# A change to a kernel

A Trainium2 kernel in raw Bass. Each change is traced through the code before it is run; then its result is given, and at the end why.

## The inputs

From the reference program:

~~~python
kernel_name = 'mk_hybrid_d2_jaxref_r8_33ad2d'
~~~

The reference program's inputs, by name, type and shape:

~~~text
L0_attn_a_x: float32 [4, 512, 256]
L0_attn_a_Wqkv: float32 [768, 256]
L0_attn_a_b_qkv: float32 [768]
L0_attn_a_Wout: float32 [256, 256]
L0_attn_a_b_out: float32 [256]
L0_ffn_W_q: float32 [256, 128]
L0_ffn_keys: float32 [2, 64, 64]
L0_ffn_down_embed: float32 [512, 256]
L0_ffn_up_embed: float32 [512, 256]
L0_ffn_gate_w: float32 [256, 1024]
L0_ffn_up_w: float32 [256, 1024]
L0_ffn_down_w: float32 [1024, 256]
L1_attn_a_W_q: float32 [256, 256]
L1_attn_a_W_k: float32 [256, 64]
L1_attn_a_W_v: float32 [256, 64]
L1_attn_a_W_o: float32 [256, 256]
L1_attn_b_W_act: float32 [256, 512]
L1_attn_b_W_val: float32 [256, 256]
L1_attn_b_W_rec: float32 [256, 512]
L1_ffn_w_gate: float32 [256, 1024]
L1_ffn_w_up: float32 [256, 1024]
L1_ffn_w_down: float32 [1024, 256]
~~~

## The kernel

This version passes the check below. Parts that the changes do not touch are left out, as marked.

~~~python
from contextlib import ExitStack
import concourse.bass as bass
import numpy as np
from concourse import mybir
F32 = mybir.dt.float32
F32R = mybir.dt.float32r
BF16 = mybir.dt.bfloat16
I32 = mybir.dt.int32
U32 = mybir.dt.uint32
ALU = mybir.AluOpType
ACT = mybir.ActivationFunctionType
AX = mybir.AxisListType.X
P = 128
B = 4
T = 512
NT = T // P
D = 256
DC = D // P
HEADS = 16
HD = D // HEADS
# ... lines 21 to 25 left out
NKEYS = 64
TOPK = 8
# ... lines 28 to 32 left out
        self.eng, self.sem, self.per = eng, sem, per
# ... lines 34 to 37 left out
    def do(self, ins):
        self.n += 1
        return ins.then_inc(self.sem, 1)
# ... lines 41 to 51 left out
class Scope:
    def __init__(self, nc, name, stack, pool=None):
        self.nc, self.name, self.stack, self.pool = nc, name, stack, pool
    def sb(self, name, shape, dt=F32):
        return self.stack.enter_context(self.nc.sbuf_tensor(f"{self.name}_{name}", shape, dt))
    def sem(self, name):
        if self.pool is None:
            return self.stack.enter_context(self.nc.semaphore(f"{self.name}_{name}"))
        self.pool.append(self.nc.alloc_semaphore(name=f"{self.name}_{name}"))
        return self.pool[-1]
class NormBuffers:
    STEPS = 2 * NT + 1 + 3 + 9
# ... lines 64 to 71 left out
        self.half = s.sb("half", [P, tiles], I32)
# ... lines 73 to 85 left out
    for _ in range(3):
# ... lines 87 to 91 left out
        last = dve.tensor_scalar(xn[:, t, :], x[:, 4 * b + t, :], nb.mv[:, first + t, 0:1], nb.y[:, first + t:first + t + 1],
                                 ALU.subtract, ALU.mult)
    return last
def transpose_row(pe, ps, bank, xn, ident):
    for c in range(DC):
        for t in range(NT):
            last = pe.transpose(ps[:, bank + c, t * P:(t + 1) * P], xn[:, t, c * P:(c + 1) * P], ident[:, :])
    return last
class Halves:
    def __init__(self, high, low):
# ... lines 102 to 108 stand in the diff
        nb = NormBuffers(s, B * NT)
        xn = s.sb("xn", [P, 2, NT, D])
        dve_steps = s.sem("dve_steps")
        xn_ready, transposed, xh_ready, xl_ready = s.sem("xn_ready"), s.sem("transposed"), s.sem("xh_ready"), s.sem("xl_ready")
        high_ready, cut_done = s.sem("high_ready"), s.sem("cut_done")
        first_in, all_in = s.sem("first_in"), s.sem("all_in")
        whole = {id(w): s.sb(f"w{k}", w.shape) for k, (w, _) in enumerate([*cut_first, *cut])}
        if queries:
            wq, kb, scores = queries
            qT = s.sb("qT", [P, T])
            q_ready, qt_ready, r_ready, r_free = s.sem("q_ready"), s.sem("qt_ready"), s.sem("r_ready"), s.sem("r_free")
        block = stack.enter_context(nc.Block())
        if cut or cut_first:
            @block.sync
            def _(sp):
                for w, _ in cut_first:
# ... lines 125 to 130 stand in the diff
                for k, (w, parts) in enumerate(cut):
                    if k % 2 == 1:
                        pool.wait_ge(high_ready, len(cut_first) + k + 1)
                        pool.tensor_tensor(parts.low[:], whole[id(w)][:], parts.high[:], ALU.subtract).then_inc(cut_done, 1)
        @block.vector
        def _(dve):
            def low_parts(weights, n, every):
                for k, (w, parts) in enumerate(weights):
                    if k % every == 0:
                        dve.wait_ge(high_ready, n + k + 1)
                        dve.tensor_tensor(parts.low[:], whole[id(w)][:], parts.high[:], ALU.subtract).then_inc(cut_done, 1)
            dve.sem_inc(xl_ready, 2)
            low_parts(cut_first, 0, 1)
            c = Chain(dve, dve_steps, NormBuffers.steps(B * NT))
            def take(b):
                dve.wait_ge(xh_ready, b + 1)
                dve.tensor_tensor(xT.low[:, :, b, :], ps[:, 4 * (b % 2):4 * (b % 2) + DC, :], xT.high[:, :, b, :], ALU.subtract).then_inc(xl_ready, 1)
            c.start(0)
            norm_stats(dve, c, g, 0, nb)
            c.end()
            norm_apply(dve, x, 0, nb, xn[:, 0, :, :]).then_inc(xn_ready, 1)
            for b in range(1, B):
                if b > 1:
                    dve.wait_ge(transposed, b - 1)
                norm_apply(dve, x, b, nb, xn[:, b % 2, :, :], 4 * b).then_inc(xn_ready, 1)
                take(b - 1)
            take(B - 1)
# ... lines 158 to 164 stand in the diff
                pe.wait_ge(cut_done, len(cut_first))
            def transposes(b):
                pe.wait_ge(xn_ready, b + 1)
                pe.wait_ge(xl_ready, b + 1)
                transpose_row(pe, ps, 4 * (b % 2), xn[:, b % 2, :, :], ident).then_inc(transposed, 1)
# ... lines 170 to 219 left out
def sparse_feed_forward(nc, name, g, w_gate, w_up, w_down, cut, out=None):
    x, ps = g["x"], g["ps"]
    with ExitStack() as outer:
        so = Scope(nc, name, outer)
        xT = Halves(so.sb("xh", [P, DC, B, T], F32R), so.sb("xl", [P, DC, B, T], F32R))
        normalise_rows(nc, name + "n", g, xT, cut)
        stack = outer.enter_context(ExitStack())
# ... lines 227 to 233 left out
        cnt = s.sb("count", [P, 4, T], BF16)
# ... lines 235 to 240 left out
        block = stack.enter_context(nc.Block())
        if out is not None:
            @block.sync
            def _(sp):
                with sp.Fori(0, B) as b:
                    sp.wait_ge(x_done, b + 3)
                    sp.sem_inc(sp_waits, 1)
                    sp.dma_start(out[:, bass.ds(4 * b, NT), :], x[:, bass.ds(4 * b, NT), :]).then_inc(stored, 16)
                sp.wait_ge(stored, 16 * B)
# ... lines 250 to 320 left out
        def _(pool):
            pool.sem_inc(low_done, 8)
            with pool.Fori(0, B) as b:
                for j in range(FC):
                    pool.wait_ge(high_done, FC * b + j + 1)
                    pool.tensor_tensor(kept.low[:, j, :], h[:, j, :], kept.high[:, j, :], ALU.subtract).then_inc(low_done, 1)
        @block.vector
        def _(dve):
# ... lines 329 to 384 left out
            select(B - 1, 1, 0)
            select(B - 1, 1, 1)
# ... lines 387 to 400 stand in the diff
        U = NT
        K8 = TOPK
        sg = s.sb("silu", [P, 2, T])
        RING, LAG = 4, 3
        h = s.sb("h", [P, RING, T])
        hc = Halves(s.sb("h_high", [P, RING, T], F32R), s.sb("h_low", [P, RING, T], F32R))
# ... lines 407 to 410 left out
        pair, rest = s.sb("pair", [P, U, K8, K8]), s.sb("rest", [P, U, K8, K8])
# ... lines 412 to 421 left out
        iota, rankw = g["iota"], g["rankw"]
# ... lines 423 to 426 left out
        arg_ready, exp_done, w_ready = s.sem("arg_ready"), s.sem("exp_done"), s.sem("w_ready")
        route_steps = s.sem("route_steps")
        block = stack.enter_context(nc.Block())
# ... lines 430 to 482 left out
        def _(act):
            act.sem_inc(silu_done, 2)
            def high_part(b, j):
                n = NCH * b + j
                act.wait_ge(prod_done, n + 3)
                act.wait_ge(down_done, n + 1)
                act.activation(hc.high[:, j % RING, :], h[:, j % RING, :], ACT.Copy).then_inc(high_done, 1)
            def batch_row(b, exp_at):
                for j in range(NCH):
                    n = NCH * b + j
                    act.wait_ge(gate_ready, n + 1)
                    act.wait_ge(prod_done, n + 1)
                    act.activation(sg[:, j % 2, :], ps[:, 2 * (j % 2), :], ACT.Silu).then_inc(silu_done, 1)
                    if j >= 1:
                        high_part(b, j - 1)
                    if j == exp_at:
                        act.wait_ge(arg_ready, b + 1)
                        act.activation(ex[:, :, :], arg[:, :, :], ACT.Exp).then_inc(exp_done, 1)
                high_part(b, NCH - 1)
            batch_row(0, 4)
            with act.Fori(1, B) as b:
                batch_row(b, 0)
        @block.gpsimd
        def _(pool):
            pool.sem_inc(low_done, RING)
            with pool.Fori(0, B) as b:
                for j in range(NCH):
                    pool.wait_ge(high_done, NCH * b + j + 1)
                    pool.tensor_tensor(hc.low[:, j % RING, :], h[:, j % RING, :], hc.high[:, j % RING, :],
                                       ALU.subtract).then_inc(low_done, 1)
# ... lines 513 to 634 left out
UNIT = 4
DATA = 48
def at_least(eng, sem, n):
    if n > 0:
        eng.wait_ge(sem, n)
class Jobs:
    def __init__(self):
        self.number, self.bank, self.freed_by, self.count, self.before = {}, {}, {}, {}, {}
        self.turns, self.in_bank = {}, {}
    def add(self, job, bank, engine):
        self.number[job] = len(self.number) + 1
        self.bank[job] = bank
        self.turns[engine] = self.turns.get(engine, 0) + 1
# ... lines 648 to 654 stand in the diff
    ROWS1 = DATA + (2 if causal else 0)
    MROW = ROWS1
    ROWS2 = MROW + 1
    UNITS = B * HEADS // UNIT
    PER_B = HEADS // UNIT * NT
# ... lines 660 to 666 stand in the diff
    n_v = KH * HD
    VJ = 2 if causal else 1
    jobs = Jobs()
    early, at = [], [([], []) for _ in range(STEPS + LAG + PVLAG + 7)]
    def projections(b):
        for k, ch in enumerate(CHUNKS):
            parts = ["plain"] if causal else ["plain", "swapped"]
            for m, part in enumerate(parts):
# ... lines 675 to 691 stand in the diff
        for v in range(VJ):
            at[t0 + 10 + v][0].append(("values", b, v))
        if b + 1 < B:
            for c in range(DC):
                at[t0 + PER_B - 2 + c][1].append(("rows", b + 1, c))
# ... lines 697 to 706 left out
    def emptied_by(job):
        kind = job[0]
        if kind in ("rows", "flip", "out") or kind == "project" and (causal or job[3] == "plain"):
            return "dve"
        return "dve" if kind == "values" and causal else "act"
    for k, job in enumerate([j for j in early if j[0] != "high"]):
# ... lines 713 to 715 left out
        for half in both:
# ... lines 717 to 719 left out
    with ExitStack() as stack:
# ... lines 721 to 724 left out
        xT = Halves(s.sb("xh", [P, DC, T], F32R), s.sb("xl", [P, DC, T], F32R))
        names = ["wq", "wk", "wv"] if causal else ["wq", "wq2", "wk", "wk2", "wv"]
        cut = {n: Halves(s.sb(n + "_high", w[n].shape, F32R), s.sb(n + "_low", w[n].shape, F32R)) for n in names}
        part = Halves(s.sb("part_high", [P, NCH, T], F32R), s.sb("part_low", [P, NCH, T], F32R))
        qs, ks = s.sb("qs", [P, 2, HEADS // 2, T], F32R), s.sb("ks", [P, 2, KT, T], F32R)
        ones = s.sb("ones", [HEADS, T], F32R)
        if causal:
            bias = Halves(s.sb("bias_high", [HEADS, T], F32R), s.sb("bias_low", [HEADS, T], F32R))
        else:
            qk, rot = s.sb("qk", [P, NCH, T]), s.sb("rot", [P, 2, T])
        va = s.sb("va", [P, 2, NT, KH, SLOT])
        negm = s.sb("negm", [P, 2, 16])
        mT = s.sb("mT", [16, 2, P], F32R)
        pr = s.sb("probs", [P, RING, UNIT, T])
# ... lines 739 to 743 left out
        stats_ready, xn_ready, w_high, w_low = s.sem("stats_ready"), s.sem("xn_ready"), s.sem("w_high"), s.sem("w_low")
        filled, const_ready, const_loaded = s.sem("filled"), s.sem("const_ready"), s.sem("const_loaded")
        ready, free = s.sem("ready"), {"dve": s.sem("free_dve"), "act": s.sem("free_act")}
        xh_ready, high_ready, low_ready = s.sem("xh_ready"), s.sem("high_ready"), s.sem("low_ready")
        rotated, turned = s.sem("rotated"), s.sem("turned")
        stack_loaded, m_loaded = [s.sem("stack_loaded0"), s.sem("stack_loaded1")], s.sem("m_loaded")
# ... lines 750 to 760 stand in the diff
            return T - kt * P if causal else T
        def key_tile(hd):
            return (hd % KH) // 2
        @block.sync
        def _(sp):
            def stacks(b, k):
                ch = CHUNKS[k]
                if b >= 2:
                    done = PER_B * (b - 2) + PER_B // 2 * (int(ch[1]) + 1)
                    sp.wait_ge(s_ready, 4 * (done if causal or ch[0] == "q" else PER_B * (b - 1)))
                if causal:
                    sp.wait_ge(free["dve"], jobs.count[("project", b, ch, "plain")])
                else:
                    sp.wait_ge(low_ready, NCH * b + k + 1)
                dst = qs if ch[0] == "q" else ks
# ... lines 776 to 778 left out
                for r, src in enumerate(parts):
                    for e in range(2):
                        sp.dma_start(dst[64 * e + 16 * r:64 * e + 16 * r + 16, b % 2, first:first + n, :].bitcast(F32),
                                     src[half * e:half * (e + 1), k, :].bitcast(F32)).then_inc(stack_loaded[int(ch[1])], 16)
            def maxima(u):
                b, grp = u // 4, u % 4
                sp.wait_ge(free["act"], jobs.count[("maxima", u)])
                for e in range(2):
                    row = 64 * e + MROW
                    sp.dma_start(qs[row:row + 1, b % 2, 2 * grp:2 * grp + 2, :].bitcast(F32),
                                 mT[8 * e:8 * e + 8, u % 2, :].bitcast(F32)).then_inc(m_loaded, 16)
            def ones_rows(dst, r0, n):
                tiles = KT if dst is ks else HEADS // 2
                for e in range(2):
# ... lines 793 to 798 stand in the diff
                ones_rows(qs, DATA, 2)
                sp.wait_ge(const_ready, 2)
                for r, src in enumerate((bias.high, bias.low)):
                    for e in range(2):
                        for buf in range(2):
                            row = 64 * e + DATA + r
                            sp.dma_start(ks[row:row + 1, buf, :, :].bitcast(F32),
                                         src[8 * e:8 * e + 8, :].bitcast(F32)).then_inc(const_loaded, 16)
# ... lines 807 to 817 left out
                maxima(4 * b + 2)
                maxima(4 * b + 3)
# ... lines 820 to 825 stand in the diff
                prev = jobs.before[job]
                if prev is not None:
                    pe.wait_ge(free[jobs.freed_by[prev]], jobs.count[prev])
                return ps[:, jobs.bank[job], :]
            def rows(b, c):
# ... lines 831 to 835 left out
            def wait_rows(b):
                job = ("rows", b, DC - 1)
                pe.wait_ge(free["dve"], jobs.count[job])
            def project(b, ch, kind):
# ... lines 840 to 850 left out
            def values(b, v):
# ... lines 852 to 855 left out
                for m in range(per):
                    t = per * v + m
                    for c in range(DC):
                        for k, (xp, wp) in enumerate(products(xT, cut["wv"])):
# ... lines 860 to 899 stand in the diff
                    pe.wait_ge(free[jobs.freed_by[job]], jobs.count[job])
                for j in range(UNIT):
                    hd = UNIT * (u % 4) + j
                    last = pe.matmul(ps[SLOT * j:SLOT * (j + 1), CTX, T - width2(kt):T], va[:, b % 2, kt, hd % KH, :],
                                     pr[:, s3 % RING, j, 0:width2(kt)], start=kt == 0, stop=kt == NT - 1,
                                     skip_group_check=True)
# ... lines 906 to 912 stand in the diff
                pe.wait_ge(ctx_out, u + 1)
                for t in range(NT):
                    last = pe.transpose(bank[:, t * P:(t + 1) * P], ctxs[:, t * P:(t + 1) * P], ident[:, :])
                last.then_inc(ready, 1)
            def merge(b, c):
                bank = take_bank(("merge", b, c))
                pe.wait_ge(free["dve"], jobs.count[("flip", 4 * b + 2 * c + 1)])
# ... lines 920 to 922 left out
            def out(b, half):
                bank = take_bank(("out", b, half))
                pe.wait_ge(free["act"], jobs.count[("merge", b, 1)])
# ... lines 926 to 931 left out
            def do(job):
                kind, *a = job
                if kind == "rows":
                    rows(*a)
                elif kind == "project":
                    project(*a)
                elif kind == "values":
                    values(*a)
                elif kind == "maxima":
                    maxima(*a)
                elif kind == "flip":
                    flip(*a)
                elif kind == "merge":
# ... lines 945 to 953 stand in the diff
            pe.wait_ge(filled, 3)
            for t, (middle, end) in enumerate(at):
                s1, s2, s3 = t, t - LAG, t - LAG - PVLAG
                if s1 < STEPS and s1 % (PER_B // 2) == 0:
                    half = s1 % PER_B // (PER_B // 2)
# ... lines 959 to 974 stand in the diff
                    context(s3)
                for job in end:
                    do(job)
        @block.scalar
        def _(act):
            def rows(b, c):
                act.wait_ge(ready, jobs.number[("rows", b, c)])
                if b > 0 and c == 0:
                    job = ("values", b - 1, VJ - 1)
                    act.wait_ge(ready, jobs.number[job])
                act.activation(xT.high[:, c, :], ps[:, jobs.bank[("rows", b, c)], :], ACT.Copy).then_inc(xh_ready, 1)
            def project(b, ch, kind):
                job, k, n = ("project", b, ch, kind), CHUNKS.index(ch), rows_of[ch]
                if causal:
                    stacked(act, b)
                    act.wait_ge(ready, jobs.number[job])
                    act.activation(part.high[0:n, k, :], ps[0:n, jobs.bank[job], :], ACT.Identity,
                                   bias=w["bqk"][0:n, k:k + 1]).then_inc(high_ready, 1)
# ... lines 993 to 996 left out
            def high(b, ch):
# ... lines 998 to 1019 left out
            def merge(b, c):
# ... lines 1021 to 1023 left out
                act.activation(ctxT[:, c, :], ps[:, MISC, :], ACT.Copy).then_inc(free["act"], 1)
            def do(job):
                kind, *a = job
                if kind == "rows":
                    rows(*a)
                elif kind == "project":
                    project(*a)
                elif kind == "high":
                    high(*a)
                elif kind == "values":
                    values(*a)
                elif kind == "maxima":
                    maxima(*a)
                elif kind == "context":
# ... lines 1038 to 1076 stand in the diff
            def low(b, ch):
                k, n = CHUNKS.index(ch), rows_of[ch]
                stacked(pool, b)
                pool.wait_ge(high_ready, NCH * b + k + 1)
                pool.tensor_tensor(part.low[0:n, k, :], qk[0:n, k, :], part.high[0:n, k, :], ALU.subtract).then_inc(low_ready, 1)
            def normalise(b):
                pool.wait_ge(stats_ready, 1)
                pool.wait_ge(ready, jobs.number[("rows", b - 1, DC - 1)])
# ... lines 1085 to 1089 left out
            def add_bias(b):
                xb = x[:, 4 * b:4 * b + NT, :]
                pool.wait_ge(xn_ready, b + 1)
                pool.tensor_tensor(xb, xb, w["bo"][:, :].unsqueeze(1).broadcast_to([P, NT, D]), ALU.add).then_inc(biased, 1)
# ... lines 1094 to 1101 stand in the diff
                add_bias(1)
            for t, both in enumerate(at):
                for half in both:
                    for job in half:
                        if not causal and job[0] == "project" and job[3] == "swapped":
# ... lines 1107 to 1114 left out
        def _(dve):
# ... lines 1116 to 1120 left out
            def rows(b, c):
# ... lines 1122 to 1124 left out
            def project(b, ch, kind):
                job, k, n = ("project", b, ch, kind), CHUNKS.index(ch), rows_of[ch]
                if causal:
                    dve.wait_ge(high_ready, NCH * b + k + 1)
                    dve.scalar_tensor_tensor(part.low[0:n, k, :], ps[0:n, jobs.bank[job], :], w["bqk"][0:n, k:k + 1],
                                             part.high[0:n, k, :], ALU.add, ALU.subtract).then_inc(free["dve"], 1)
                elif kind == "plain":
                    if b > 0:
                        dve.wait_ge(low_ready, NCH * (b - 1) + k + 1)
                    dve.wait_ge(ready, jobs.number[job])
                    dve.tensor_tensor(qk[0:n, k, :], ps[0:n, jobs.bank[job], :], w["cos" + ch[0]][0:n, :],
                                      ALU.mult).then_inc(free["dve"], 1)
            def values(b, v):
                if causal:
                    job = ("values", b, v)
                    if b >= 2:
                        dve.wait_ge(pv_done, PER_B * (b - 1))
                    dve.wait_ge(ready, jobs.number[job])
                    dve.tensor_tensor(va[:, b % 2, 2 * v:2 * v + 2, :, 0:HD],
# ... lines 1144 to 1149 stand in the diff
                    dve.wait_ge(ready, jobs.number[("merge", u // 4 - 1, 1)])
                cden.start(u)
                got = ps[:, MISC, :].rearrange("p (t j s) -> p t j s", t=NT, j=UNIT)
                cden.step(dve.reciprocal(rden[:, :, :], got[:, :, :, HD]))
                grp = u % 4
                dve.tensor_tensor(ctx[:, :, UNIT * HD * grp:UNIT * HD * (grp + 1)].rearrange("p t (j d) -> p t j d", j=UNIT),
                                  got[:, :, :, 0:HD], rden[:, :, :].unsqueeze(3).broadcast_to([P, NT, UNIT, HD]),
                                  ALU.mult).then_inc(free["dve"], 1)
            def out(b, half):
                dve.wait_ge(ready, jobs.number[("out", b, half)])
# ... lines 1160 to 1162 left out
                dve.tensor_tensor(xb, xb, ps[:, MISC, :].rearrange("p (t d) -> p t d", t=2), ALU.add).then_inc(free["dve"], 1)
            def do(job):
                kind, *a = job
                if kind == "rows":
                    rows(*a)
                elif kind == "project":
                    project(*a)
                elif kind == "values":
                    values(*a)
                elif kind == "flip":
# ... lines 1173 to 1211 stand in the diff
    x, ps, ident = g["x"], g["ps"], g["ident"]
    with ExitStack() as stack:
        s = Scope(nc, name, stack, g["to_clear"])
        nb = NormBuffers(s)
        xn = s.sb("xn", [P, NT, D])
        xT = s.sb("xT", [P, DC, T])
        negm = s.sb("negm", [P, DC])
        pr = s.sb("probs", [P, DC, D])
# ... lines 1220 to 1223 left out
        max_ready, exp_done, att_ready, at_ready = s.sem("max_ready"), s.sem("exp_done"), s.sem("att_ready"), s.sem("at_ready")
        attt_ready, out_ready, x_done = s.sem("attt_ready"), s.sem("out_ready"), s.sem("x_done")
        block = stack.enter_context(nc.Block())
# ... lines 1227 to 1233 stand in the diff
                for i in range(DC):
                    for t in range(NT):
                        last = pe.matmul(ps[:, 0, i * D:(i + 1) * D], xn[:, t, i * P:(i + 1) * P], xn[:, t, :],
# ... lines 1237 to 1261 left out
        def _(act):
            def exp_and_copy(b):
                act.wait_ge(max_ready, b + 1)
                for i in range(DC):
                    act.activation(pr[:, i, :], ps[:, 0, i * D:(i + 1) * D], ACT.Exp, bias=negm[:, i:i + 1],
                                   accum_out=den[:, i:i + 1]).then_inc(exp_done, 1)
                act.wait_ge(tr_ready, b + 1)
                act.activation(xT[:, :, :], ps[:, 1:3, :], ACT.Copy).then_inc(xt_ready, 1)
            def copy_attention(b):
                act.wait_ge(at_ready, b + 1)
                act.activation(attT[:, :, :], ps[:, 3, :].rearrange("p (j i) -> p j i", j=DC), ACT.Copy).then_inc(attt_ready, 1)
            exp_and_copy(0)
            with act.Fori(1, B) as b:
                copy_attention(b - 1)
                exp_and_copy(b)
            copy_attention(B - 1)
# ... lines 1278 to 1314 left out
def gated_scan(nc, name, g, w_act, w_val, w_rec, key):
    x, ps, ident = g["x"], g["ps"], g["ident"]
    with ExitStack() as outer:
# ... lines 1318 to 1321 left out
        with ExitStack() as stack:
# ... lines 1323 to 1325 left out
            xT = s.sb("xT", [P, DC, T + 1])
# ... lines 1327 to 1336 left out
            block = stack.enter_context(nc.Block())
            @block.tensor
            def _(pe):
                pe.sem_inc(zsig_done, 1)
                pe.sem_inc(rsig_done, 1)
                pe.wait_ge(g["loaded"], g["loads"][key])
                pe.wait_ge(zero_done, 1)
                with pe.Fori(0, B) as b:
                    pe.wait_ge(xn_ready, b + 1)
                    transpose_row(pe, ps, 0, xn, ident).then_inc(transposed, 1)
                    pe.wait_ge(xt_ready, b + 1)
                    pe.wait_ge(zsig_done, b + 1)
                    for part in range(2):
# ... lines 1350 to 1490 left out
            def _(act):
                act.sem_inc(out_ready, 2)
                with act.Fori(0, B // 2) as i:
                    for r in range(2):
                        b = 2 * i + r
                        act.wait_ge(prefix_done, b + 1)
                        act.wait_ge(out_ready, b + 1)
                        act.activation(kv[:, r, :, :], zz[:, :, b, :], ACT.Copy).then_inc(kv_ready, 1)
            @block.tensor
            def _(pe):
                with pe.Fori(0, B // 2) as i:
                    for r in range(2):
                        b = 2 * i + r
                        pe.wait_ge(kv_ready, b + 1)
                        pe.wait_ge(taken, b + 1)
                        for t in range(NT):
                            for k in range(2):
                                last = pe.matmul(ps[:, 2 * r + t // 2, (t % 2) * D:(t % 2 + 1) * D],
                                                 kv[:, r, k, t * P:(t + 1) * P], w_val[:, k, :], start=k == 0, stop=k == 1)
                        last.then_inc(out_ready, 1)
def stages(nc, a, out):
    with ExitStack() as stack:
        def place(names, into):
            return {n: into.enter_context(nc.sbuf_tensor("sb_" + n, list(a[n].shape), a[n].dtype)) for n in names}
# ... lines 1515 to 1521 stand in the diff
        att1 = ["a1_wq", "a1_wq2", "a1_wk", "a1_wk2", "a1_wv", "a1_wo", "a1_cosq", "a1_sinq", "a1_cosk", "a1_sink"]
# ... lines 1523 to 1529 stand in the diff
        def clear_semaphores():
            nc.clear_and_free_semaphores(g["to_clear"])
# ... lines 1532 to 1582 stand in the diff
        sparse_feed_forward(nc, "mlp1", g, *halves.values(), cut=[], out=out)
def bf16_bits(v):
# ... lines 1585 to 1589 left out
def shape_constants():
    slopes = 1.0 / 2.0 ** (np.arange(1, HEADS + 1, dtype=np.float32) * np.float32(8.0 / HEADS))
    bias = (np.arange(1 - T, 1, dtype=np.float32)[None, :] * slopes[:, None]).astype(np.float32)
# ... lines 1593 to 1596 left out
    for which, heads in (("q", HEADS // 2), ("k", 4)):
# ... lines 1598 to 1601 left out
    return {
# ... lines 1603 to 1605 left out
        "iota": np.tile(np.arange(NKEYS, dtype=np.float32), (P, 1)),
        "rankw": np.tile(TOPK - np.arange(TOPK, dtype=np.float32), (P, 1)),
        **turn,
    }
def rows(w):
# ... lines 1611 to 1613 left out
def laid_out(v):
    half = INTER // 2
    member = np.array([4 * (P * hf + p) + r for hf in range(2) for r in range(4) for p in range(P)])
    paired = np.array([2 * p + part for part in range(2) for p in range(P)])
    kb = np.zeros((P, B, P), np.float32)
# ... lines 1619 to 1628 left out
        "a0_bqk": np.ascontiguousarray(np.stack([bq[:P], bk[:P], bq[P:], bk[P:]], 1)), "a0_bv": np.tile(bqkv[2 * D:], (P, 1)),
# ... lines 1630 to 1656 left out
~~~

## The check

Each version is built for the chip and then run in the instruction-level simulator with its race detector on. The run must end, and the outputs must be finite and agree with the reference within bounds. A version can fail by a data race, a semaphore race, a deadlock, NaN or inf, wrong values, a read of memory that it has not written, or a refusal by the build. The simulator fills memory that was never written with NaN and refuses most reads of bytes that still belong to an earlier tile. The race detector takes semaphore waits and drains, with what follows from them, as order. Queue order serves between TensorE's matmuls and transposes, except in the row-tile case below; on another engine it does not order a compute instruction's write after an earlier compute instruction's read, whatever the distance. It also counts as data races, when nothing orders them, two engines on one PSUM bank and 32-partition quadrant, reads included; two matmuls from different row tiles of one tiling mode into one bank and quadrant; and two Pool instructions in which different Q7 cores both read or both write the same 16 partitions, the cores being counted from each operand's start partition. A wait on an engine's compute instruction covers its earlier compute instructions. Most reads of SBUF or PSUM bytes last written under another tensor's name are refused, padding included.

## Change 1, to the kernel above

~~~diff
--- before.py
+++ after.py
@@ -102,7 +102,7 @@
         self.high, self.low = high, low
 def products(a, b):
     return [(a.high, b.high), (a.high, b.low), (a.low, b.high)]
-def normalise_rows(nc, name, g, xT, cut, queries=None, cut_first=()):
+def normalise_rows(nc, name, g, xT, cut, queries=None, cut_first=(), load_later=()):
     x, ps, ident = g["x"], g["ps"], g["ident"]
     with ExitStack() as stack:
         s = Scope(nc, name, stack, g["to_clear"])
@@ -125,6 +125,8 @@
                     sp.dma_start(whole[id(w)][:], w).then_inc(first_in, 16)
                 for w, _ in cut:
                     sp.dma_start(whole[id(w)][:], w).then_inc(all_in, 16)
+                for dst, src in load_later:
+                    sp.dma_start(dst, src).then_inc(g["loaded"], 16)
         if cut:
             @block.gpsimd
             def _(pool):
@@ -158,7 +160,6 @@
             low_parts(cut, len(cut_first), 2)
         @block.tensor
         def _(pe):
-            pe.wait_ge(g["loaded"], g["loads"]["ident"])
             if queries:
                 pe.wait_ge(g["loaded"], g["loads"]["router"])
             if cut_first:
@@ -387,14 +388,14 @@
             add_to_x(B - 2)
             select(B - 1, 1, 2)
             add_to_x(B - 1)
-def expert_feed_forward(nc, name, g, w, cut, cut_first):
+def expert_feed_forward(nc, name, g, w, cut, cut_first, load_later=()):
     w_gate, w_up, w_down, w_de, w_ue = (w[n] for n in ("gate", "up", "down", "de", "ue"))
     x, ps, ident = g["x"], g["ps"], g["ident"]
     with ExitStack() as outer:
         so = Scope(nc, name, outer)
         xT = Halves(so.sb("xh", [P, DC, B, T], F32R), so.sb("xl", [P, DC, B, T], F32R))
         scores = so.sb("scores", [P, B * NT, P])
-        normalise_rows(nc, name + "n", g, xT, cut, (w["wq"], w["kb"], scores), cut_first)
+        normalise_rows(nc, name + "n", g, xT, cut, (w["wq"], w["kb"], scores), cut_first, load_later)
         stack = outer.enter_context(ExitStack())
         s = Scope(nc, name + "m", stack, g["to_clear"])
         NCH = FC + EC
@@ -648,7 +649,7 @@
         self.freed_by[job], self.count[job] = engine, self.turns[engine]
         self.before[job] = self.in_bank.get(bank)
         self.in_bank[bank] = job
-def attention(nc, name, g, w, causal):
+def attention(nc, name, g, w, causal, load_first=(), load_rest=(), load_later=()):
     x, ps, ident, identb = g["x"], g["ps"], g["ident"], g["identb"]
     KH = HEADS if causal else 4
     KT = KH // 2
@@ -660,7 +661,7 @@
     STEPS = UNITS * NT
     LAG, PVLAG = 7, 1
     RING = PVLAG + 2
-    MISC, CTX = 7, 6
+    SC, CTX, MISC = 4, 6, 7
     CHUNKS = ["q0", "k0", "q1", "k1"] if causal else ["q0", "k0", "q1"]
     NCH = len(CHUNKS)
     rows_of = {ch: P if causal or ch[0] == "q" else KH * HD for ch in CHUNKS}
@@ -675,17 +676,20 @@
                 yield k, m, ("project", b, ch, part)
     for c in range(DC):
         early.append(("rows", 0, c))
-    early += [job for _, _, job in projections(0)]
+    for k, m, job in projections(0):
+        early.append(job)
+        if not causal and k > 0 and m == 1:
+            early.append(("high", 0, CHUNKS[k - 1]))
     if not causal:
-        early += [("high", 0, ch) for ch in CHUNKS]
+        early.append(("high", 0, CHUNKS[-1]))
     for v in range(VJ):
         early.append(("values", 0, v))
     for c in range(DC):
-        early.append(("rows", 1, c))
+        at[3 + c][1].append(("rows", 1, c))
     for b in range(1, B):
         t0 = PER_B * (b - 1)
         for k, m, job in projections(b):
-            t = t0 + [1, 2, 3, 5][k]
+            t = t0 + ([5, 6, 7, 8] if b == 1 else [1, 2, 3, 5])[k]
             at[t][m].append(job)
             if not causal and m == 1:
                 at[t + 2][0].append(("high", b, job[2]))
@@ -750,11 +754,18 @@
         r1_ready, r1_free = s.sem("r1_ready"), s.sem("r1_free")
         s_ready, exp_done, pv_done = s.sem("s_ready"), s.sem("exp_done"), s.sem("pv_done")
         ctx_out, x_done, biased = s.sem("ctx_out"), s.sem("x_done"), s.sem("biased")
+        x0_in, first_in, rest_in = s.sem("x0_in"), s.sem("first_in"), s.sem("rest_in")
         block = stack.enter_context(nc.Block())
         loads = [16 * 6 * sum(ch[1] == str(half) for ch in CHUNKS) for half in range(2)]
         def stacked(eng, b):
             for half in range(2):
                 at_least(eng, stack_loaded[half], loads[half] * b)
+        def wait_weights(eng, sem, n):
+            if causal:
+                eng.wait_ge(sem, n)
+            else:
+                eng.wait_ge(g["loaded"], g["loads"]["att1"])
+        FIRST, REST = 16 * (len(load_first) - (1 if causal else 0)), 16 * len(load_rest)
         def width1(qt):
             return (qt + 1) * P if causal else T
         def width2(kt):
@@ -793,6 +804,10 @@
                     for buf in range(2):
                         sp.dma_start(dst[64 * e + r0:64 * e + r0 + n, buf, :, :].bitcast(F32),
                                      ones[0:n * tiles, :].bitcast(F32)).then_inc(const_loaded, 16)
+            for k, (dst, src) in enumerate(load_first):
+                sp.dma_start(dst, src).then_inc(x0_in if causal and k == 0 else first_in, 16)
+            for dst, src in load_rest:
+                sp.dma_start(dst, src).then_inc(rest_in, 16)
             sp.wait_ge(filled, 3)
             ones_rows(ks, MROW, 1)
             if causal:
@@ -820,6 +835,8 @@
             sp.wait_ge(m_loaded, 32 * UNITS)
             stacked(sp, B)
             sp.wait_ge(const_loaded, 16 * (16 if causal else 4))
+            for dst, src in load_later:
+                sp.dma_start(dst, src).then_inc(g["loaded"], 16)
         @block.tensor
         def _(pe):
             def take_bank(job):
@@ -860,40 +877,42 @@
                             last = pe.matmul(bank[:, m * n_v:(m + 1) * n_v], xp[:, c, t * P:(t + 1) * P], wp[:, c, :],
                                              start=c == 0 and k == 0, stop=c == DC - 1 and k == 2)
                 last.then_inc(ready, 1)
-            def score1(n):
-                s1, j = n // UNIT, n % UNIT
-                u, qt = s1 // NT, s1 % NT
-                b, hd = u // 4, UNIT * (u % 4) + j
-                e = 64 * (hd % 2)
+            def scores1(n):
+                u, qt = n // 2 // NT, n // 2 % NT
+                b = u // 4
                 at_least(pe, r1_free, n - 1)
-                last = pe.matmul(ps[:, hd % 2, 0:width1(qt)], qs[e:e + ROWS1, b % 2, hd // 2, qt * P:(qt + 1) * P],
-                                 ks[e:e + ROWS1, b % 2, key_tile(hd), 0:width1(qt)], start=True, stop=True)
-                if not causal:
-                    last.then_inc(r1_ready, 1)
-            def mask1(s1, half):
-                qt = s1 % NT
-                for bank in range(2):
-                    pe.matmul(ps[:, bank, qt * P:(qt + 1) * P], identb[:, :], w["mask_qk"][:, :],
+                for k in range(2):
+                    hd = UNIT * (u % 4) + 2 * (n % 2) + k
+                    e = 64 * k
+                    last = pe.matmul(ps[:, 2 * (n % 2) + k, 0:width1(qt)], qs[e:e + ROWS1, b % 2, hd // 2, qt * P:(qt + 1) * P],
+                                     ks[e:e + ROWS1, b % 2, key_tile(hd), 0:width1(qt)], start=True, stop=True)
+                    if not causal:
+                        last.then_inc(r1_ready, 1)
+            def masks1(n):
+                qt = n // 2 % NT
+                for k in range(2):
+                    pe.matmul(ps[:, 2 * (n % 2) + k, qt * P:(qt + 1) * P], identb[:, :], w["mask_qk"][:, :],
                               start=False, stop=True, skip_group_check=True).then_inc(r1_ready, 1)
-            def score2(s2, k):
+            def scores2(m):
+                s2 = m // 2
                 u, kt = s2 // NT, s2 % NT
-                j = k ^ 1
-                b, hd = u // 4, UNIT * (u % 4) + j
-                e = 64 * (hd % 2)
-                pair = 2 * s2 + k // 2
-                at_least(pe, exp_done, pair - 1)
-                last = pe.matmul(ps[:, 2 + 2 * (pair % 2) + j % 2, 0:width2(kt)], ks[e:e + ROWS2, b % 2, key_tile(hd), kt * P:(kt + 1) * P],
-                                 qs[e:e + ROWS2, b % 2, hd // 2, T - width2(kt):T], start=True, stop=True)
-                if not causal:
-                    last.then_inc(s_ready, 1)
-            def mask2(s2, half):
-                for j in (2 * half, 2 * half + 1):
-                    pe.matmul(ps[:, 2 + 2 * ((2 * s2 + half) % 2) + j % 2, 0:P], identb[:, :], w["mask_kq"][:, :],
+                b = u // 4
+                for k in range(2):
+                    hd = UNIT * (u % 4) + 2 * (m % 2) + k
+                    e = 64 * k
+                    at_least(pe, exp_done, 2 * m + k - 1)
+                    last = pe.matmul(ps[:, SC + k, 0:width2(kt)], ks[e:e + ROWS2, b % 2, key_tile(hd), kt * P:(kt + 1) * P],
+                                     qs[e:e + ROWS2, b % 2, hd // 2, T - width2(kt):T], start=True, stop=True)
+                    if not causal:
+                        last.then_inc(s_ready, 1)
+            def masks2():
+                for k in range(2):
+                    pe.matmul(ps[:, SC + k, 0:P], identb[:, :], w["mask_kq"][:, :],
                               start=False, stop=True, skip_group_check=True).then_inc(s_ready, 1)
             def context(s3):
                 u, kt = s3 // NT, s3 % NT
                 b = u // 4
-                pe.wait_ge(exp_done, 2 * s3 + 2)
+                pe.wait_ge(exp_done, UNIT * (s3 + 1))
                 if kt == 0:
                     at_least(pe, ctx_out, u)
                     job = ("values", b, VJ - 1)
@@ -906,7 +925,7 @@
                 last.then_inc(pv_done, 1)
             def maxima(u):
                 bank = take_bank(("maxima", u))
-                pe.wait_ge(r1_free, 16 * (u + 1))
+                pe.wait_ge(r1_free, 2 * NT * (u + 1))
                 pe.transpose(bank[0:16, 0:P], negm[:, u % 2, :], ident[:, :]).then_inc(ready, 1)
             def flip(u):
                 bank = take_bank(("flip", u))
@@ -945,9 +964,10 @@
                     merge(*a)
                 elif kind == "out":
                     out(*a)
-            pe.wait_ge(g["loaded"], g["loads"][w["key"]])
+            wait_weights(pe, first_in, FIRST)
             for job in early:
                 do(job)
+            wait_weights(pe, rest_in, REST)
             for who in free:
                 at_least(pe, free[who], max([jobs.count[j] for j in early if j in jobs.number and jobs.freed_by[j] == who], default=0))
             pe.wait_ge(const_loaded, 16 * (16 if causal else 4))
@@ -959,16 +979,16 @@
                     pe.wait_ge(stack_loaded[half], loads[half] * (s1 // PER_B + 1))
                 if 0 <= s2 < STEPS and s2 % NT == 0:
                     pe.wait_ge(m_loaded, 32 * (s2 // NT + 1))
-                for k in range(UNIT):
+                for half in range(2):
                     if s1 < STEPS:
-                        score1(UNIT * s1 + k)
-                        if causal and k % 2 == 1:
-                            mask1(s1, k // 2)
+                        scores1(2 * s1 + half)
                     if 0 <= s2 < STEPS:
-                        score2(s2, k)
-                        if causal and k % 2 == 1:
-                            mask2(s2, k // 2)
-                    if k == 1:
+                        scores2(2 * s2 + half)
+                    if causal and s1 < STEPS:
+                        masks1(2 * s1 + half)
+                    if causal and 0 <= s2 < STEPS:
+                        masks2()
+                    if half == 0:
                         for job in middle:
                             do(job)
                 if 0 <= s3 < STEPS:
@@ -1038,39 +1058,41 @@
                     context(*a)
                 elif kind == "merge":
                     merge(*a)
-            act.wait_ge(g["loaded"], g["loads"][w["key"]])
-            for n in names:
-                act.activation(cut[n].high[:], w[n][:], ACT.Copy).then_inc(w_high, 1)
+            wait_weights(act, first_in, FIRST)
             if causal:
                 act.activation(bias.high[:, :], w["bias"][:, :], ACT.Copy).then_inc(const_ready, 1)
+            for n in names:
+                if n == "wv":
+                    at_least(act, rest_in, REST)
+                act.activation(cut[n].high[:], w[n][:], ACT.Copy).then_inc(w_high, 1)
             for job in early:
                 do(job)
             for t, (middle, end) in enumerate(at):
                 s2 = t - LAG
                 for half, todo in enumerate((middle, end)):
                     if 0 <= s2 < STEPS:
-                        pair = 2 * s2 + half
                         at_least(act, pv_done, s2 - RING + 1)
-                        act.wait_ge(s_ready, 2 * pair + 2)
-                        bank, n = 2 + 2 * (pair % 2), width2(s2 % NT)
-                        act.activation(pr[:, s2 % RING, 2 * half:2 * half + 2, 0:n], ps[:, bank:bank + 2, 0:n], ACT.Exp,
-                                       scale=HD ** -0.5).then_inc(exp_done, 1)
+                        n = width2(s2 % NT)
+                        for k in range(2):
+                            j = 2 * half + k
+                            act.wait_ge(s_ready, UNIT * s2 + j + 1)
+                            act.activation(pr[:, s2 % RING, j, 0:n], ps[:, SC + k, 0:n], ACT.Exp,
+                                           scale=HD ** -0.5).then_inc(exp_done, 1)
                     for job in todo:
                         do(job)
         @block.gpsimd
         def _(pool):
-            pool.wait_ge(g["loaded"], g["loads"][w["key"]])
             for k, n in enumerate(names):
                 pool.wait_ge(w_high, k + 1)
                 pool.tensor_tensor(cut[n].low[:], w[n][:], cut[n].high[:], ALU.subtract).then_inc(w_low, 1)
-            if causal:
-                pool.wait_ge(const_ready, 1)
-                pool.tensor_tensor(bias.low[:, :], w["bias"][:, :], bias.high[:, :], ALU.subtract).then_inc(const_ready, 1)
+            wait_weights(pool, rest_in, REST)
             def turn(b, ch):
                 k, n = CHUNKS.index(ch), rows_of[ch]
                 sin = w["sin" + ch[0]]
                 pool.wait_ge(free["act"], jobs.count[("project", b, ch, "swapped")])
                 pool.tensor_tensor(rot[0:n, k % 2, :], rot[0:n, k % 2, :], sin[0:n, :], ALU.mult).then_inc(rotated, 1)
+                if b == 0:
+                    return
                 pool.wait_ge(free["dve"], jobs.count[("project", b, ch, "plain")])
                 pool.wait_ge(rotated, NCH * b + k + 1)
                 pool.tensor_tensor(qk[0:n, k, :], qk[0:n, k, :], rot[0:n, k % 2, :], ALU.add).then_inc(turned, 1)
@@ -1094,8 +1116,6 @@
             for job in early:
                 if not causal and job[0] == "project" and job[3] == "swapped":
                     turn(0, job[2])
-                if job[0] == "high":
-                    low(0, job[2])
             normalise(1)
             if causal:
                 add_bias(0)
@@ -1144,6 +1164,15 @@
                                       ps[:, jobs.bank[job], :].rearrange("p (t h d) -> p t h d", t=2, h=KH),
                                       w["bv"][:, :].rearrange("p (h d) -> p h d", h=KH).unsqueeze(1).broadcast_to([P, 2, KH, HD]),
                                       ALU.add).then_inc(free["dve"], 1)
+            def turned0(ch):
+                k, n = CHUNKS.index(ch), rows_of[ch]
+                dve.wait_ge(free["dve"], jobs.count[("project", 0, ch, "plain")])
+                dve.wait_ge(rotated, k + 1)
+                dve.tensor_tensor(qk[0:n, k, :], qk[0:n, k, :], rot[0:n, k % 2, :], ALU.add).then_inc(turned, 1)
+            def low0(ch):
+                k, n = CHUNKS.index(ch), rows_of[ch]
+                dve.wait_ge(high_ready, k + 1)
+                dve.tensor_tensor(part.low[0:n, k, :], qk[0:n, k, :], part.high[0:n, k, :], ALU.subtract).then_inc(low_ready, 1)
             def flip(u):
                 dve.wait_ge(ready, jobs.number[("flip", u)])
                 if u % 4 == 0 and u > 0:
@@ -1173,39 +1202,38 @@
                     flip(*a)
                 elif kind == "out":
                     out(*a)
+                elif kind == "high" and a[0] == 0:
+                    turned0(a[1])
+                    low0(a[1])
             def row_max(n):
-                s1, j = n // UNIT, n % UNIT
-                u, qt = s1 // NT, s1 % NT
-                if u >= 2 and n % 16 == 0:
+                u, qt, half = n // 2 // NT, n // 2 % NT, n % 2
+                if u >= 2 and n % (2 * NT) == 0:
                     dve.wait_ge(ready, jobs.number[("maxima", u - 2)])
-                dve.wait_ge(r1_ready, n + 1)
-                col = 8 * (j % 2) + 4 * (j // 2) + qt
-                m = negm[:, u % 2, col:col + 1]
-                dve.tensor_reduce(m, ps[:, j % 2, 0:width1(qt)], AX, ALU.max, negate=True).then_inc(r1_free, 1)
+                dve.wait_ge(r1_ready, 2 * n + 2)
+                m = negm[:, u % 2, :].rearrange("p (e c) -> p e c", e=2)[:, :, NT * half + qt]
+                dve.tensor_reduce(m, ps[:, 2 * half:2 * half + 2, 0:width1(qt)], AX, ALU.max, negate=True).then_inc(r1_free, 1)
             if causal:
-                dve.wait_ge(g["x0_loaded"], 16)
+                dve.wait_ge(x0_in, 16)
             c0 = Chain(dve, norm0_steps, NormBuffers.steps(NT))
             c0.start(0)
             norm_stats(dve, c0, g, 0, nb0)
             c0.end()
             norm_apply(dve, x, 0, nb0, xn).then_inc(xn_ready, 1)
-            dve.wait_ge(g["loaded"], g["loads"][w["key"]])
+            if causal:
+                dve.wait_ge(const_ready, 1)
+                dve.tensor_tensor(bias.low[:, :], w["bias"][:, :], bias.high[:, :], ALU.subtract).then_inc(const_ready, 1)
+            wait_weights(dve, rest_in, REST)
             for job in early:
-                if job[1] == 0:
-                    do(job)
+                do(job)
             c = Chain(dve, norm_steps, NormBuffers.steps((B - 1) * NT))
             c.start(0)
             norm_stats(dve, c, g, 1, nb)
             c.end()
             dve.tensor_scalar(minus[:, :], nb.mv[:, :, 0], -1.0, None, ALU.mult).then_inc(stats_ready, 1)
-            for job in early:
-                if job[1] == 1:
-                    do(job)
             for t, (middle, end) in enumerate(at):
                 for half, todo in enumerate((middle, end)):
                     if t < STEPS:
-                        for k in range(2):
-                            row_max(UNIT * t + 2 * half + k)
+                        row_max(2 * t + half)
                     for job in todo:
                         do(job)
 def feature_attention(nc, name, g):
@@ -1227,7 +1255,6 @@
         @block.tensor
         def _(pe):
             pe.sem_inc(exp_done, 2)
-            pe.wait_ge(g["loaded"], g["loads"]["ident"])
             def energy(b):
                 pe.wait_ge(xn_ready, b + 1)
                 pe.wait_ge(exp_done, 2 * b + 2)
@@ -1515,7 +1542,6 @@
         x = stack.enter_context(nc.sbuf_tensor("x", [P, B * NT, D], F32))
         ps = stack.enter_context(nc.psum_tensor("ps", [P, 8, T], F32))
         loaded = stack.enter_context(nc.semaphore("loaded"))
-        x0_loaded = stack.enter_context(nc.semaphore("x0_loaded"))
         common = ["ident", "identb", "iota", "rankw"]
         att0 = ["a0_wq", "a0_wk", "a0_bqk", "a0_wv", "a0_bv", "a0_bias", "a0_mask_qk", "a0_mask_kq", "a0_wo", "a0_bo"]
         ffn0 = ["f0_gate", "f0_up", "f0_down", "f0_de", "f0_ue"]
@@ -1523,7 +1549,7 @@
         ffn1 = ["f1_gate", "f1_up", "f1_down"]
         scan = ["s_act", "s_rec", "s_val"]
         sb, loads, issued = {}, {}, [0]
-        sb.update(place(common, stack))
+        sb.update(place([*common, "f0_kb"], stack))
         def place_halves(names, into):
             return {n: Halves(*(into.enter_context(nc.sbuf_tensor(f"{n}_{part}", list(a[n].shape), F32R))
                                 for part in ("high", "low"))) for n in names}
@@ -1532,51 +1558,33 @@
             g["to_clear"].clear()
         def w_of(prefix, names):
             return {n[len(prefix):]: sb[n] for n in names if n.startswith(prefix)}
-        def load(sp, names, key):
-            for n in names:
-                sp.dma_start(sb[n][:], a[n]).then_inc(loaded, 16)
+        def loading(names, key):
             issued[0] += 16 * len(names)
             loads[key] = issued[0]
-        g = dict(x=x, to_clear=[], x0_loaded=x0_loaded, ps=ps, loaded=loaded, loads=loads, ident=sb["ident"], identb=sb["identb"],
+            return [(sb[n][:], a[n]) for n in names]
+        g = dict(x=x, to_clear=[], ps=ps, loaded=loaded, loads=loads, ident=sb["ident"], identb=sb["identb"],
                  iota=sb["iota"], rankw=sb["rankw"])
         with ExitStack() as first:
             sb.update(place(att0, first))
-            with nc.Block() as block:
-                @block.sync
-                def _(sp):
-                    sp.dma_start(x[:, 0:NT, :], a["x"][:, 0:NT, :]).then_inc(x0_loaded, 16)
-                    load(sp, common + att0, "att0")
-                    sp.dma_start(x[:, NT:, :], a["x"][:, NT:, :]).then_inc(loaded, 16)
-                    issued[0] += 16
-                    loads["att0"] = issued[0]
-                    loads["ident"] = issued[0]
-            attention(nc, "attn0", g, dict(w_of("a0_", att0), key="att0"), True)
+            first_names = ["ident", "a0_wq", "a0_wk", "a0_bqk", "a0_bias"]
+            rest_names = [n for n in [*att0, "identb"] if n not in first_names]
+            attention(nc, "attn0", g, w_of("a0_", att0), True,
+                      [(x[:, 0:NT, :], a["x"][:, 0:NT, :]), *[(sb[n][:], a[n]) for n in first_names]],
+                      [*[(sb[n][:], a[n]) for n in rest_names], (x[:, NT:, :], a["x"][:, NT:, :])],
+                      loading(["iota", "rankw", "f0_kb"], "router"))
         clear_semaphores()
+        sb.update(place(att1, stack))
         early = stack.enter_context(ExitStack())
-        sb.update(place(["f0_kb"], early))
-        with nc.Block() as block:
-            @block.sync
-            def _(sp):
-                load(sp, ["f0_kb"], "router")
         halves = place_halves(["f0_wq", *ffn0], early)
         experts = dict({n[3:]: w for n, w in halves.items()}, kb=sb["f0_kb"])
         expert_feed_forward(nc, "moe0", g, experts, cut=[(a[n], halves[n]) for n in ffn0],
-                            cut_first=[(a["f0_wq"], halves["f0_wq"])])
+                            cut_first=[(a["f0_wq"], halves["f0_wq"])], load_later=loading(att1, "att1"))
         feature_attention(nc, "feat", g)
         expert_feed_forward(nc, "moe1", g, experts, cut=[], cut_first=[])
         early.close()
         clear_semaphores()
         sb.update(place(scan, stack))
-        second = stack.enter_context(ExitStack())
-        sb.update(place(att1, second))
-        with nc.Block() as block:
-            @block.sync
-            def _(sp):
-                load(sp, att1, "att1")
-                sp.wait_ge(loaded, issued[0])
-                load(sp, scan, "scan")
-        attention(nc, "attn1", g, dict(w_of("a1_", att1), key="att1"), False)
-        second.close()
+        attention(nc, "attn1", g, w_of("a1_", att1), False, load_later=loading(scan, "scan"))
         halves = place_halves(ffn1, stack)
         sparse_feed_forward(nc, "mlp0", g, *halves.values(), cut=[(a[n], halves[n]) for n in ffn1])
         gated_scan(nc, "scan", g, sb["s_act"], sb["s_val"], sb["s_rec"], "scan")
~~~

### Trace

1. Hunks, in order.
- `normalise_rows`: new `load_later`; its SP issues DMAs incrementing `g["loaded"]`. PE loses the `loads["ident"]` wait.
- `expert_feed_forward`, `attention`: pass load lists.
- Constants: SC=4 (banks 4, 5), CTX=6, MISC=7.
- Schedule: early `high` jobs interleaved, `rows(1,c)` moved to `at[3+c][1]`, `projections(1)` at steps 5 to 8.
- New semaphores `x0_in`, `first_in`, `rest_in`; helper `wait_weights`.
- `scores1`/`masks1` use banks 0-3, `scores2`/`masks2` banks 4-5; `r1_free` counts pairs, `exp_done` counts heads.
- ACT: one Exp per head. Pool: bias.low and b=0 turning and low leave for DVE.
- DVE: `turned0`, `low0`, two-bank `row_max`.
- `feature_attention`: `ident` wait gone.
- `stages`: load blocks removed; `f0_kb` and att1 placed in `stack`.

2. Are banks 0-3 reused safely? `scores1(n)` waits `r1_free` n-1. Bank pair n%2 was last used by n-2, whose `row_max` raises `r1_free` to n-1. For n=2 it waits 1, and n=127 waits 126, after row_max 125. `row_max(n)` waits `r1_ready` 2n+2, with two increments per n, from `masks1` (causal) or the matmuls. The two row tiles k=0, 1 write different banks. `at_least(pe, r1_free, n - 1)` closes it.

3. Does `negm` keep its columns? The old column was 8*(j%2)+4*(j//2)+qt; the new view is [e, 4*half+qt] with e=k, the same. Input [P,2,w] reduces to [P,2], which fits. `maxima(u)` waits 2*NT*(u+1)=8(u+1), and a unit has 8 values of n. Refill for u>=2 waits on the maxima(u-2) transpose. Consistent.

4. Banks 4-5: `scores2(m)` for k waits `exp_done` 2m+k-1. Zero-based Exp number 2m+k-2 was the last reader, so the count matches exactly. ACT waits `s_ready` UNIT*s2+j+1, which is 2m+k+1. `context(s3)` waits 4(s3+1). SP's `s_ready` thresholds were already four per step. At m=0 nothing is awaited; at m=1, k=0 one Exp is. The Exp at s2 needs pv_done s2-2, from contexts up to s2-3, which PE issued in earlier steps, so there is no cycle here.

5. First and rest loads in attn0: FIRST=16*(6-1)=80 (ident, wq, wk, bqk, bias); x rows 0-3 have `x0_in`=16. REST: six a0 names, identb and the rest of x, 8*16=128. ACT reads bias, wq, wk after 80 and wv after 128. Pool reads w[n] only after `w_high`, hence after ACT's wait. DVE's bias.low follows `const_ready` 1. Masks, identb and wo follow PE's REST wait, bv DVE's, bo Pool's. Each wait is for the full total, so partial completions cannot mislead it.

6. b=0 turning in attn1. DVE order: q0 plain, k0 plain, turned0(q0), low0(q0), q1 plain, k0 and q1 high jobs. turned0(q0) needs Pool's `rotated` 1, which needs ACT's q0 swapped copy. ACT reaches high(q0) after k0 swapped; PE supplies both without DVE beyond its freed banks. `low_ready` passes from DVE to Pool only behind `stacked(pool, b)`, which follows SP's stacks of b=0, which wait on `low_ready` 1 to 3. ACT's `high` body and swapped body are left out. No cycle appears in printed lines.

7. Later steps: rows(1) at 3 and 4 precede projections(1) at 5-8, and values(1) at 10, 11. PE needs `m_loaded` 32 at t=7. Would SP put stacks(1) ahead of maxima(0)? SP's order is in lines left out, so this stays undecided and carries no verdict.

8. Removed `ident` waits: PE waited on `first_in` 80 in attn0, and ident is among those five, so its own earlier wait covers later blocks. iota and rankw now arrive with `f0_kb` under "router"; DVE reads them in a block after the one in which PE waits for router. Placement puts att1 (about 15.5 KiB, if shapes follow D, HD and T) below the MoE buffers and through the tail; the total cannot be formed.

9. Does `loaded` still identify its loads? `loading` gives router=48, att1=48+160=208, scan=256. At the end of attn0, SP does
`sp.dma_start(dst, src).then_inc(g["loaded"], 16)` three times (iota, rankw, f0_kb) and waits for none. `clear_semaphores` handles only `g["to_clear"]`; `loaded` is allocated apart.

10. In moe0's `normalise_rows` SP issues f0_wq with `first_in`, the five ffn0 tensors with `all_in`, then ten att1 DMAs each adding 16 to `loaded`. No `loaded` wait stands between the router DMAs and these; the printed SP body is only those loops. In the same block PE does `pe.wait_ge(g["loaded"], g["loads"]["router"])`, value 48.

11. Can att1's increments meet that wait? With f0_kb unfinished, iota and rankw give 32; one att1 DMA gives 48 and PE goes on to read `kb` unlanded. Would queue order forbid it? All come from SP, but the Trainium skill's DMA page says completion is not FIFO per issuing engine, and warns that two DMAs in flight on one semaphore can fill each other's count. A block boundary waits on engines; no printed line there waits on these DMAs.

12. Is there a comparable case in the old code? There the router load was the only thing adding to `loaded` until moe1 was over, and `sp.wait_ge(loaded, issued[0])` stood between att1 and scan. The removed block took that wait with it. For scan the loss is harmless: attn1's engines wait for 208 early, and SP issues scan only after final waits that depend on them. For router against att1 nothing replaces it.

13. Ranking: score banks, counts and the split load in attn0 hold. The `loaded` threshold 48 in moe0 can be met by increments of different groups, a semaphore race visible to the detector whatever the timing. A kb data race is its consequence. SP's hidden order (deadlock) and space remain lesser possibilities. The forecast is a semaphore race on `loaded` in moe0's normalise block.

Verdict before the run: it fails with a semaphore race (chance of passing: 24 in 100).

### Result

The version failed with a semaphore race.

~~~text
SemaphoreRace: SP (I-4006) increments semaphore 108:moe0n_first_in from 0 to 16 but is not ordered after Pool (I-4002), which cleared it: on hardware the increment may land before that and be discarded.
~~~

## Trying a fix

Pool's I-4002 clears semaphore 108, now reused as `moe0n_first_in`; SP's I-4006 raises it from 0 to 16 for the `cut_first` load. Nothing orders the increment after the clear, so it can be lost. The change set this off by removing the block that loaded `f0_kb` after `clear_semaphores()`: its end made all engines meet after Pool's clear. The block before `attn1` went the same way. This is not the trace's race on `loaded`, but steps 10 and 11 rightly leave a second one there: att1 can fill router's 48. A repair can order every engine after both clears. A block inside `clear_semaphores` does so, and its SP wait for `issued[0]`, 48 and then 208, also puts the old loads before new increments.

~~~diff
--- before.py
+++ after.py
@@ -1557,4 +1557,8 @@
             nc.clear_and_free_semaphores(g["to_clear"])
             g["to_clear"].clear()
+            with nc.Block() as block:
+                @block.sync
+                def _(sp):
+                    sp.wait_ge(loaded, issued[0])
         def w_of(prefix, names):
             return {n[len(prefix):]: sb[n] for n in names if n.startswith(prefix)}
~~~

The earlier version passed with a block after each clear, so the block's end should order SP and the other engines behind Pool. When the bodies are built, `issued[0]` is 48 and then 208, with those DMAs already issued, so the new waits can end. Later increments of `loaded` follow them, which closes the router hazard. No tensor is added. What remains is a fault hidden in moe0 or attn1, above all SP's left-out order in attn1. Chance of passing: 77 in 100.

The patched version passed the check.

The pass bears out that order after the reported clear was missing. The patch supplies it after both clears; it was not run on a chip. No run tested the second block or the wait for `issued[0]` alone, nor reported a race on `loaded`. That a block's end gathers all engines, and that number 108 served an earlier stage, is inferred. Given up is the overlap of moe0's start with the router load. Before attn1 the new block's wait for 208 is extra order: PE, ACT, Pool and DVE wait for that count in attn1 themselves.

## Why change 1 failed

An increment that follows a clear of its semaphore must be ordered after that clear: the rule comes from the message. Before the change, likely the boundary of the block that issued the `f0_kb` load protected moe0's first increments.

A second rule governs `loaded`, though no run showed a fault there: an increment that could fill a wait's count in place of one that the wait counted is safe only when ordered after that wait or after the increments it counted.

A chip can be harmed too: the message says the increment may be discarded, and the Trainium skill's architecture page says engines run unsynchronized except through semaphores. `first_in` would then miss its 16, likely a hang; its waiter is left out.

The trace in hindsight. The forecast named the right kind of failure but the wrong cause: step 13's race was on `loaded`. Step 9 quoted `clear_semaphores` and step 10 reached `first_in`, yet neither asked what orders one after the other; step 12 saw removed blocks only for their waits. Step 12, "the only thing adding to `loaded` until moe1 was over", is false: att0's load added 15 DMAs, 240, earlier, all awaited. The other printed counts (80, 128, 48, 208, 256) hold. Steps 10 and 11 were right that att1 could fill the count of 48, but the reported run did not get to show it, and the patched version orders it away. Step 11's claim on block boundaries was a guess; the pass agrees that they order engines and says nothing of DMAs. Step 1 is too broad on the turning at b=0: Pool still multiplies by `sin` and raises `rotated`, and only the add that raises `turned` moves to DVE. Steps 6 and 7 rested on left-out lines; the pass of the patched version shows no deadlock there in the simulator.

To carry over. When a change removes a block, or any other order, between a clear-and-free of semaphores and the next stage, check what else orders that stage's increments of the cleared semaphores after the clear, since a freed number may be handed out again.
